# A change to a kernel

A Trainium2 kernel in raw Bass. Each change is traced through the code before it is run; then its result is given, and at the end why.

## The inputs

From the reference program:

~~~python
kernel_name = 'mk_decoder_preln_d1_seqx_r4_0d55a5'
~~~

The reference program's inputs, by name, type and shape:

~~~text
x: float32 [4, 1024, 256]
ctx_1024: float32 [4, 64, 256]
L0_attn_log_A: float32 [256, 64]
L0_attn_B_param: float32 [256, 64]
L0_attn_C_param: float32 [256, 64]
L0_attn_D_param: float32 [256]
L0_attn_log_dt: float32 [256]
L0_attn_ln_gamma: float32 [256]
L0_attn_ln_beta: float32 [256]
L0_attn_W_out: float32 [256, 256]
L0_attn_b_out: float32 [256]
L0_xattn_W_out: float32 [256, 256]
L0_xattn_b_out: float32 [256]
L0_ffn_w1_w: float32 [1024, 256]
L0_ffn_w1_s: float32 [1024]
L0_ffn_w2_w: float32 [1024, 256]
L0_ffn_w2_s: float32 [1024]
L0_ffn_h1_w: float32 [1024, 1024]
L0_ffn_h1_s: float32 [1024]
L0_ffn_h2_w: float32 [1024, 1024]
L0_ffn_h2_s: float32 [1024]
L0_ffn_w3_w: float32 [256, 1024]
L0_ffn_w3_s: float32 [256]
~~~

## The kernel

This version passes the check below. Parts that the changes do not touch are left out, as marked.

~~~python
import numpy as np
import concourse.bass as bass
from concourse import mybir
from contextlib import ExitStack
F32 = mybir.dt.float32
F32R = mybir.dt.float32r
I32 = mybir.dt.int32
ACT = mybir.ActivationFunctionType
ALU = mybir.AluOpType
AX = mybir.AxisListType
P = 128
BATCH, T, DM = 4, 1024, 256
N = 64
L = 64
CH = T // L
BC = BATCH * CH
TOK = BATCH * T
TILES = TOK // P
KEYS, HEADS, HD = 64, 16, 16
HID = 1024
BLK = 512
NBLK = TOK // BLK
TPB = BLK // P
EPS = 1e-5
DH = DM // P
HC = HID // P
OCT = 8
GRP = 16
NGRP = DM // GRP
def mixer_program(nc, ctx, a, t):
    def sb(name, shape, dt=F32):
        return ctx.enter_context(nc.sbuf_tensor(name, shape, dt))
    def sem(name):
        return ctx.enter_context(nc.semaphore(name))
    V = sb("V", [P, DM, BC])
# ... lines 36 to 65 left out
    TG = [ring[:, 1024 * k:1024 * (k + 1)] for k in range(2)]
    EE = [ring[:, 1024 * (2 + k):1024 * (3 + k)] for k in range(2)]
# ... lines 68 to 102 left out
    NW = 3 + HC
    EARLY = 5
    def tg_load(e, g, p):
        e.dma_start(TG[p][0:L, :], bass.AP(t["kr_h"], g * (GRP * L), [[1, L], [1, GRP * L]])).then_inc(T_in[p], 16)
    def al_load(e, g, p):
        e.dma_start(EE[p][0:L, :], bass.AP(t["alS_h"], g * (GRP * N), [[0, L], [1, GRP * N]])).then_inc(A_in[p], 16)
    block = ctx.enter_context(nc.Block())
    @block.sync
    def _(e):
        for v, dst in ((a["logA"], natA), (a["Bp"], natB), (a["Cp"], natC)):
            e.dma_start(dst, v.rearrange("(h p) n -> p h n", p=P)).then_inc(coef_in, 16)
        for h in range(DH):
            e.dma_start(dtc[:, h:h + 1], a["log_dt"][h * P:(h + 1) * P].rearrange("(p o) -> p o", o=1)).then_inc(coef_in, 16)
        for u in range(2):
            e.dma_start(stage[:, u, :].rearrange("p (c k) -> p c k", c=4), w1v[u]).then_inc(w_in[u], 16)
        e.dma_start(context, a["ctx"].rearrange("b s d -> s b d")).then_inc(c_in, 16)
        for row, c in ((0, P), (N, 0)):
            e.dma_start(edit[row:row + 1, 0, c:c + P], a["Dp"][c:c + P].rearrange("(o d) -> o d", o=1)).then_inc(d_in, 16)
        for k in range(TILES // 4):
            e.dma_start(xres[:, 4 * k:4 * k + 4, :], xv[k]).then_inc(x_in, 16)
        e.wait_ge(coef, 4)
        e.dma_start(alS.rearrange("(h p) n -> p h n", p=P), al3[:, 0:DH, :]).then_inc(al_st, 16)
        for v, dst in ((a["gamma"], gam), (a["beta"], bet), (a["ab"], bo)):
            e.dma_start(dst[:, :], v.partition_broadcast(P)).then_inc(bc_in, 16)
        e.wait_ge(w_t, 1)
        e.dma_start(stage[:, 0, 0:512].rearrange("p (c k) -> p c k", c=2), awv).then_inc(w_in[0], 16)
        e.wait_ge(d_add, 4)
        e.dma_start(V[N:P, P:DM, :], V[0:N, 0:P, :]).then_inc(g_moved, 16)
        for v in range(2):
            e.wait_ge(w_t, v + 2)
            e.dma_start(stage[:, (1 + v) % 2, :], h1v[v]).then_inc(w_in[(1 + v) % 2], 16)
        with e.Fori(0, HC // 2 - 1) as k:
            for q in range(2):
                e.wait_ge(w_t, 2 * k + (q + 4))
                e.dma_start(stage[:, 1 - q, :], h1v[bass.ds(2 * k + (q + 2), 1)].rearrange("a p k -> (a p) k")).then_inc(w_in[1 - q], 16)
        w2v = a["w2"].rearrange("(u c p) k -> u p c k", c=4, p=P)
        e.wait_ge(c_t, 1)
        for u in range(2):
            e.dma_start(ahead_w2[u], w2v[u]).then_inc(ahead, 16)
        e.wait_ge(al_st, 16)
        for s in kr_st:
            e.wait_ge(s, 32)
        e.wait_ge(kr_pad, 16)
        for g in range(2):
            al_load(e, g, g)
            tg_load(e, g, g)
        with e.Fori(1, NGRP // 2) as it:
            for p in range(2):
                e.wait_ge(h_ps, 4 * it + (2 * p - 2))
                al_load(e, 2 * it + p, p)
                e.wait_ge(y_ps, 4 * it + (2 * p - 2))
                tg_load(e, 2 * it + p, p)
        for v, c0, n in ((a["s1"], 0, HC), (a["s2"], HC, HC), (a["hs1"], 2 * HC, HC), (a["hs2"], 3 * HC, HC), (a["s3"], 4 * HC, DH)):
            for c in range(n):
                e.dma_start(t["scl"][:, c0 + c:c0 + c + 1], v[c * P:(c + 1) * P].rearrange("(p o) -> p o", o=1)).then_inc(scl_in, 16)
        e.wait_ge(x1_rdy, 2)
        e.dma_start(t["x1t"][:, :].rearrange("p (j d) -> p j d", j=TPB), xres[:, 0:TPB, :]).then_inc(ahead, 16)
        with e.Fori(0, NBLK // 2) as it:
            for p in range(2):
                e.wait_ge(x1_rdy, 2 * it + (p + 2))
                e.dma_start(x1v[bass.ds(2 * it + p, 1)].rearrange("a p j d -> (a p) j d"),
                            xres[:, bass.ds(8 * it + 4 * p, 4), :]).then_inc(x1_st[p], 16)
        for s in x1_st:
            e.wait_ge(s, 16 * NBLK // 2)
        e.wait_ge(ahead, 48)
        e.wait_ge(scl_in, 16 * (4 * HC + DH))
    @block.gpsimd
    def _(e):
        e.memset(ident[:, :], 0.0).then_inc(const, 1)
        e.memset(rev[:, :], 0.0).then_inc(const, 1)
        e.memset(ones[:, :], 1.0).then_inc(const, 1)
        e.memset(mhalf[:, :], -0.5).then_inc(const, 1)
        e.iota(esc[:, :], [[0, 1]], base=-L, channel_multiplier=1, allow_small_or_imprecise_dtypes=True).then_inc(const, 1)
        e.wait_ge(const, 5)
        e.affine_select(out=ident[:, :], in_=ident[:, :], compare_op=ALU.not_equal, fill=1.0, base=0,
                        pattern=[[-1, P]], channel_multiplier=1).then_inc(const, 1)
        for h in range(2):
            blk = rev[64 * h:64 * h + 64, 64 * h:64 * h + 64]
            e.wait_ge(const, 6 + h)
            e.affine_select(out=blk, in_=blk, compare_op=ALU.not_equal, fill=1.0, base=-63,
                            pattern=[[1, 64]], channel_multiplier=1).then_inc(const, 1)
        e.wait_ge(const, 8)
        e.dma_start(kr[:, DM * L:DM * L + L], rev[0:1, L:2 * L]).then_inc(kr_pad, 16)
        e.wait_ge(coef_t, 1)
        e.wait_ge(al_st, 16)
        for p in range(2):
            e.memset(EE[p][N:P, :], 0.0).then_inc(ezero, 1)
        def inverse(g):
            e.wait_ge(var_rdy, 2 * g + 2)
            e.tensor_tensor(rs[:, :, bass.ds(4 * g, 4)], sv[:, :, bass.ds(4 * g, 4)], mhalf[:, :, :], ALU.pow).then_inc(powd, 1)
        def gamma(g):
            for j in range(4):
                e.wait_ge(z_rdy, 4 * g + (j + 1))
                e.tensor_tensor(zt[:, j, :], zt[:, j, :], gam[:, :], ALU.mult).then_inc(z_g, 1)
        e.wait_ge(ezero, 2)
        inverse(0)
        e.wait_ge(bc_in, 48)
        with e.Fori(0, TILES // 4 - 1) as g:
            inverse(g + 1)
            gamma(g)
        gamma(TILES // 4 - 1)
        def mask(g, p, turn):
            e.wait_ge(T_in[p], 16 * turn)
            e.sem_inc(step_g, 1)
            v = TG[p][0:L, :].rearrange("p (d t) -> p d t", d=GRP)
            e.affine_select(out=v, in_=v, compare_op=ALU.is_ge, fill=0.0, base=L - 1,
                            pattern=[[0, GRP], [-1, L]], channel_multiplier=-1).then_inc(t_mask, 1)
        with e.Fori(0, NGRP // 2) as it:
            for p in range(2):
                mask(2 * it + p, p, it + 1)
        with e.Fori(0, NBLK // 2) as it:
            for p in range(2):
                e.wait_ge(zb_rdy, 8 * it + 4 * (p + 1))
                for j in range(4):
                    v = zb[p][:, j * DM:(j + 1) * DM]
                    e.tensor_tensor(v, v, bo[:, :], ALU.add).then_inc(zb_b, 1)
    @block.scalar
    def _(e):
# ... lines 221 to 227 left out
        def w_evac(u, dst, src):
            e.wait_ge(w_t, u + 1)
            e.activation(dst, src, ACT.Copy).then_inc(w_ev, 1)
# ... lines 231 to 235 left out
        def h1_evac(v, q):
            w_evac(3 + v, t["h1T"][:, :, bass.ds(P * v, P)], wps[1 - q][:, :].rearrange("p (k o) -> p k o", k=HC))
# ... lines 238 to 244 left out
        def row_store(u):
            e.wait_ge(k_ev, u + 1)
            c = (u + 4) % 8 * 2048
            e.dma_start(kr[0, c:c + 2048].rearrange("(q m) -> q m", q=4), ksb[0:P:32, u % 4, :]).then_inc(kr_st[u % 4], 16)
# ... lines 249 to 268 left out
        def decays(p, turn):
            e.wait_ge(A_in[p], 16 * turn)
            e.activation(EE[p][0:L, :], EE[p][0:L, :], ACT.Exp, scale=esc[:, :]).then_inc(e_rdy, 1)
        def entries(g, p):
            e.activation(TG[p][N:P, :], Vf[N:P, bass.ds(g * (GRP * L), GRP * L)], ACT.Copy).then_inc(g_cp, 1)
        def turns(it, half, last):
            for q in range(4):
                o = 4 * it + q
                e.wait_ge(y_ps, o + 1)
                e.activation(Vf[64 * half:64 * half + 64, bass.ds(o * 512 - half * (P * BC), 512)], yps[q % 2][0:L, :], ACT.Copy).then_inc(y_out, 1)
                if q % 2 == 0 and not last:
                    decays(q // 2, it + 2)
                elif not last:
                    entries(2 * it + (2 + q // 2), q // 2)
# ... lines 283 to 330 left out
        def shifts(g, q):
            e.wait_ge(powd, g + 1)
            e.scalar_tensor_tensor(ng[:, :, bass.ds(4 * g, 4)], mv4[:, q, :, 0].unsqueeze(1).to_broadcast([P, 2, 4]), -1.0,
                                   rs[:, :, bass.ds(4 * g, 4)], ALU.mult, ALU.mult).then_inc(nm_rdy, 1)
        def stats(g, q, chunks=None):
            def between(*tiles):
                if chunks is not None:
                    for j in tiles:
                        to_chunks(chunks, j)
# ... lines 340 to 410 left out
    def _(e):
# ... lines 412 to 416 left out
        def w_transposes(u, ps, srcs):
            for n, src in enumerate(srcs):
                ins = e.transpose(ps[:, n * P:(n + 1) * P], src, ident[:, :])
            ins.then_inc(w_t, 1)
        def early_unit(u):
            e.wait_ge(w_in[u % 2], 16 * (u // 2 + 1))
            if u >= 2:
                e.wait_ge(w_ev, u - 1)
            w_transposes(u, wps[u % 2], [stage[:, u % 2, n * P:(n + 1) * P] for n in range(4 if u == 2 else 8)])
# ... lines 426 to 430 left out
                c = (DH * b + h) * KEYS
                ins = e.transpose(pair[1][:, c:c + KEYS], context[:, b, h * P:(h + 1) * P], ident[0:KEYS, 0:KEYS])
        ins.then_inc(c_t, 1)
        e.wait_ge(g_row, 7)
        e.wait_ge(d_add, 4)
        for u in range(8):
            if u >= 2:
                e.wait_ge(k_ev, u - 1)
            row = 0 if u < 4 else N
            for q in range(4):
                c = u % 4 * 32 + q * 8
                ins = e.matmul(kps[u % 2][32 * q:32 * q + 32, :], ones[row:row + N, 0:32], Vf[row:row + N, c * L:(c + 8) * L], start=True, stop=True)
            ins.then_inc(k_ps, 1)
        for u in range(2, EARLY):
            early_unit(u)
        with e.Fori(0, HC // 2 - 1) as k:
            for q in range(2):
                e.wait_ge(w_in[1 - q], 16 * k + 16 * (3 + q))
                e.wait_ge(w_ev, 2 * k + (q + 4))
                w_transposes(0, wps[1 - q], [stage[:, 1 - q, n * P:(n + 1) * P] for n in range(8)])
        e.wait_ge(zt_free, TILES + 4)
        e.wait_ge(ezero, 2)
        def states(o8, q, first_wait):
            e.wait_ge(*first_wait)
            for c in range(OCT):
                rhs = V4[:, bass.ds(o8 + c, 1), :, 0:CH - 1].rearrange("p a b c -> p (a b) c")
                out = hps[q % 2][0:N, c * BC:(c + 1) * BC].rearrange("p (b c) -> p b c", b=BATCH)[:, :, 1:CH]
                k = (q % 2) * OCT + c
                ins = e.matmul(out, EE[q // 2 % 2][:, k * N:(k + 1) * N], rhs, start=True, stop=True)
            ins.then_inc(h_ps, 1)
        def outputs(o8, q):
            e.sem_inc(step_t, 1)
            for c in range(OCT):
                k = (q % 2) * OCT + c
                rhs = V[:, bass.ds(o8 + c, 1), :].rearrange("p a c -> p (a c)")
                ins = e.matmul(yps[q % 2][0:L, c * BC:(c + 1) * BC], TG[q // 2][:, k * L:(k + 1) * L], rhs, start=True, stop=True)
            ins.then_inc(y_ps, 1)
        def turn(it, last):
            for q in range(4):
                if not (last and q == 3):
                    if q % 2 == 1:
                        e.wait_ge(e_rdy, 2 * it + ((q + 1) // 2 + 1))
                    states(32 * it + OCT * (q + 1), (q + 1) % 4, (h_scan, 4 * it + (q + 2)))
                if q % 2 == 0:
                    e.wait_ge(t_mask, 2 * it + (q // 2 + 1))
                    e.wait_ge(g_cp, 2 * it + (q // 2 + 1))
                e.wait_ge(h_scan, 4 * it + (q + 3))
                if not (isinstance(it, int) and 4 * it + q < 2):
                    e.wait_ge(y_out, 4 * it + (q - 1))
                outputs(32 * it + OCT * q, q)
        e.wait_ge(e_rdy, 1)
        states(0, 0, (h_scan, 1))
        turn(0, False)
        with e.Fori(1, DM // OCT // 4 - 1) as it:
            turn(it, False)
        turn(DM // OCT // 4 - 1, True)
        def y_transposes(i):
            if i >= 2:
                e.wait_ge(y_tev, i - 1)
            for c in range(8):
                ins = e.transpose(pair[i % 2][:, c * P:(c + 1) * P], V[:, 0:P, 8 * i + c], rev[:, :])
            ins.then_inc(y_t, 1)
        def project(i):
            e.wait_ge(y_tev, i + 1)
            if i >= 2:
                e.wait_ge(x1a, i - 1)
            for j in range(TPB):
                for h in range(DH):
                    ins = e.matmul(pair[2 + i % 2][:, j * DM:(j + 1) * DM], yT[i % 2][:, h * BLK + j * P:h * BLK + (j + 1) * P],
                                   woT[:, h, :], start=(h == 0), stop=(h == DH - 1))
            ins.then_inc(pr_ps, 1)
        e.wait_ge(w_ev, NW)
        e.wait_ge(y_out, DM // OCT)
        y_transposes(0)
        for i in range(NBLK):
            if i + 1 < NBLK:
                y_transposes(i + 1)
            project(i)
def attention_ffn_program(nc, ctx, a, t):
    def sb(name, shape, dt=F32):
        return ctx.enter_context(nc.sbuf_tensor(name, shape, dt))
    def sem(name):
        return ctx.enter_context(nc.semaphore(name))
    h1 = [sb("h1hi", [P, HC, BLK], F32R), sb("h1lo", [P, HC, BLK], F32R)]
    h2 = [sb("h2hi", [P, HC, BLK], F32R), sb("h2lo", [P, HC, BLK], F32R)]
    zT = [sb("zThi", [P, DH * BLK], F32R), sb("zTlo", [P, DH * BLK], F32R)]
    w2T = sb("w2T", [P, DH, HID], F32R)
    w3T = sb("w3T", [P, HC, DM], F32R)
    xr = sb("xr", [P, TPB * DM])
    nat = sb("nat", [P, TPB, DM])
    qa = sb("qa", [P, DH, BLK])
    prob = sb("prob", [P, 2, BLK])
    pT = sb("pT", [P, 4, BLK])
    kblk = sb("kblk", [P, BLK])
    vblk = sb("vblk", [P, DM])
    xwoT = sb("xwoT", [P, DH, DM])
    xbo = sb("xbo", [P, DM])
    hmask = sb("hmask", [P, 4])
    st = sb("st2", [P, TPB, 6])
    mv = sb("mv2", [P, TPB, 2])
    lnv = sb("lnv", [P, 3, TPB])
    ve, rs, mh = lnv[:, 0, :], lnv[:, 1, :], lnv[:, 2, :]
    red = sb("red", [P, 3, 2, 8])
    bits = sb("bits", [P, P], I32)
    most = sb("most", [P, 1], I32)
    warm = sb("warm", [P, 2])
    bit_row = bits[0:1, :]
    pair, ident, scl = t["pair"], t["ident"], t["scl"]
    x1d, x2d = t["x1d"], t["x2d"]
    w1T, h1T = t["w1T"], t["h1T"]
    keysT, x1t, vb, sg = (t[n] for n in ("keysT", "x1t", "vb", "sg"))
    h2T = sb("h2T", [P, HC, HID], F32R)
    stage = [vb[:, :, :].rearrange("p a t -> p (a t)"), sg[:, :, :].rearrange("p a t -> p (a t)")]
    t_ps = [pair[3][:, 512 * k:512 * (k + 1)] for k in range(2)]
    h_ps = [pair[k // 2][:, 512 * (k % 2):512 * (k % 2) + 512] for k in range(4)]
    sc1, sc2, sch, sc3 = scl[:, 0:8], scl[:, 8:16], (scl[:, 16:24], scl[:, 24:32]), scl[:, 32:34]
    w_in = [sem("pw_in0"), sem("pw_in1")]
    names = ("pw_t", "pw_ev", "xbo_in", "mk", "k_rdy", "v_rdy2", "vb0",
             "stat2", "aggr2", "var_rdy", "rstd", "nat_rdy", "nat_t", "x1b", "sc_ps", "mx", "sub", "exped", "summed", "rcp", "p_rdy",
             "p_t", "t_ev", "av", "wo_ps", "x2a", "x2_rdy", "z_hi", "z_lo", "mm", "sg_rdy", "v_rdy", "hi", "lo", "o_ev", "o_t", "fin1", "fin",
             "x1_in", "v_in", "xr_in", "x2_st", "out_st", "step_v2", "step_s2", "raw_in", "checked", "folded", "col_st", "row_in", "flagged", "warm", "step_g2")
    S = {n: sem(n) for n in names}
    def blk_rows(d, i):
        return d.rearrange("(k j p) d -> k p j d", j=TPB, p=P)[bass.ds(i, 1)].rearrange("a p j d -> (a p) j d")
    w3v = a["w3"].rearrange("(u p) k -> u p k", p=P)
    h2v = a["h2"].rearrange("(u p) k -> u p k", p=P)
    xwv = a["xW"].rearrange("(c p) k -> p c k", p=P)
    NW = 5 + HC
    UNITS_AT = [2, 4, 6, 8, 10]
    raw_wide = [a[n].rearrange("(i p) k -> i p k", p=P) for n in ("h1", "h2")]
    raw_narrow = [a["w1"].rearrange("(i p) k -> i p k", p=P), a["w2"].rearrange("(i p) k -> i p k", p=P),
                  a["w3"].rearrange("(i r) (q k) -> i (r q) k", i=NBLK, q=4)]
    sg_flat = sg[:, :, :].rearrange("p a t -> p (a t)")
    CHECK = [10, 11, 12]
    TURN = [2, 5, 8, 11]
    SCORES_AT = [1, 3, 6]
    VALUES_AT = [6, 12]
    block = ctx.enter_context(nc.Block())
    @block.sync
    def _(e):
        def unit_load(u):
            dst = stage[u % 2]
            e.wait_ge(S["pw_t"], u - 1)
            if u == 2:
                e.dma_start(dst[:, 0:512].rearrange("p (c k) -> p c k", c=2), xwv).then_inc(w_in[u % 2], 16)
            else:
                e.dma_start(dst, w3v[u - 3] if u < 5 else h2v[u - 5]).then_inc(w_in[u % 2], 16)
        def attn_loads(j):
            if not (isinstance(j, int) and j == 0):
                e.wait_ge(S["x2_st"], 16 * j)
                e.sem_inc(S["step_s2"], 1)
                e.wait_ge(S["nat_rdy"], 8 * j)
                e.dma_start(x1t[:, :].rearrange("p (j d) -> p j d", j=TPB), blk_rows(x1d, j)).then_inc(S["x1_in"], 16)
            e.wait_ge(S["av"], 2 * j)
            seq = j // (T // BLK)
            for d in range(2):
                e.dma_start(vblk[KEYS * d:KEYS * (d + 1), :], a["ctx"][bass.ds(seq, 1)].rearrange("a s d -> (a s) d")).then_inc(S["v_in"], 16)
        def x2_store(j):
            e.wait_ge(S["x2_rdy"], j + 1)
            e.dma_start(blk_rows(x2d, j), x1t[:, :].rearrange("p (j d) -> p j d", j=TPB)).then_inc(S["x2_st"], 16)
        def res_load(i):
            e.wait_ge(S["x2_st"], 16 * i + 16)
            e.wait_ge(S["out_st"], 16 * i)
            e.dma_start(xr[:, :].rearrange("p (j d) -> p j d", j=TPB), blk_rows(x2d, i)).then_inc(S["xr_in"], 16)
        def raw_loads(i):
            for k, src in enumerate(raw_wide):
                e.wait_ge(*((S["v_rdy"], 8 * i + 8) if k == 0 else (S["checked"], 12 * i + 5)))
                e.dma_start(sg_flat, src[bass.ds(i, 1)].rearrange("a p k -> (a p) k")).then_inc(S["raw_in"], 16)
            e.wait_ge(S["checked"], 12 * i + 9)
            for k, src in enumerate(raw_narrow):
                e.dma_start(sg_flat[:, k * DM:(k + 1) * DM], src[bass.ds(i, 1)].rearrange("a p k -> (a p) k")).then_inc(S["raw_in"], 16)
        def out_store(i):
            e.wait_ge(S["fin"], i + 1)
            e.dma_start(blk_rows(a["out"].rearrange("b t d -> (b t) d"), i), xr[:, :].rearrange("p (j d) -> p j d", j=TPB)).then_inc(S["out_st"], 16)
        attn_loads(0)
        e.dma_start(xbo[:, :], a["xb"].partition_broadcast(P)).then_inc(S["xbo_in"], 16)
        for u in range(2, NW):
            unit_load(u)
        x2_store(0)
        attn_loads(1)
        with e.Fori(0, NBLK - 2) as i:
            res_load(i)
            raw_loads(i)
            x2_store(i + 1)
            attn_loads(i + 2)
            out_store(i)
        res_load(NBLK - 2)
        raw_loads(NBLK - 2)
        x2_store(NBLK - 1)
        out_store(NBLK - 2)
        res_load(NBLK - 1)
        raw_loads(NBLK - 1)
        e.wait_ge(S["folded"], 2)
        e.dma_start(t["flag_col"], most[:, :]).then_inc(S["col_st"], 16)
        e.wait_ge(S["col_st"], 16)
        e.dma_start(bit_row, t["flag_col"].rearrange("p o -> o p")).then_inc(S["row_in"], 16)
        out_store(NBLK - 1)
        e.wait_ge(S["out_st"], 16 * NBLK)
    @block.gpsimd
    def _(e):
        e.memset(hmask[:, :], 1.0).then_inc(S["mk"], 1)
        e.memset(mh, -0.5).then_inc(S["mk"], 1)
        e.wait_ge(S["mk"], 2)
        for d in range(2):
            half = hmask[64 * d:64 * d + 64, :]
            e.affine_select(out=half, in_=half, compare_op=ALU.is_ge, fill=0.0, base=0, pattern=[[-HD, 4]], channel_multiplier=1).then_inc(S["mk"], 1)
        e.wait_ge(S["mk"], 4)
        for d in range(2):
            half = hmask[64 * d:64 * d + 64, :]
            e.affine_select(out=half, in_=half, compare_op=ALU.is_ge, fill=0.0, base=HD - 1, pattern=[[HD, 4]], channel_multiplier=-1).then_inc(S["mk"], 1)
        e.wait_ge(S["mk"], 6)
        def rstd(n):
            e.wait_ge(S["var_rdy"], n + 1)
            e.tensor_tensor(rs, ve, mh, ALU.pow).then_inc(S["rstd"], 1)
        def out_bias(j):
            e.wait_ge(S["nat_rdy"], 8 * j + 4)
            for m in range(TPB):
                v = x1t[:, m * DM:(m + 1) * DM]
                e.tensor_tensor(v, v, xbo[:, :], ALU.add).then_inc(S["x1b"], 1)
        def keys(j):
            e.wait_ge(S["sc_ps"], 4 * j)
            for h in range(DH):
                src = keysT[:, bass.ds(j % NBLK // (T // BLK) * (DH * KEYS) + h * KEYS, KEYS)].unsqueeze(1).to_broadcast([P, 4, KEYS])
                e.tensor_tensor(kblk[:, h * 256:(h + 1) * 256].rearrange("p (g k) -> p g k", g=4), src,
                                hmask[:, :].unsqueeze(2).to_broadcast([P, 4, KEYS]), ALU.mult).then_inc(S["k_rdy"], 1)
        def values_clear(j):
            e.wait_ge(S["v_in"], 32 * j + 32)
            for d in range(2):
                e.wait_ge(S["v_rdy2"], 2 * j + d)
                e.sem_inc(S["step_g2"], 1)
                heads = vblk[KEYS * d:KEYS * (d + 1), :].rearrange("p (r g d) -> p r g d", g=2, d=HD)
                e.memset(heads[:, :, 1 - d, :], 0.0).then_inc(S["v_rdy2"], 1)
            e.wait_ge(S["v_rdy2"], 2 * j + 2)
        def body(i, attn):
            if attn:
                rstd(2 * i + 2)
            for m in range(HC - 2):
                e.wait_ge(S["hi"], 24 * i + (m + 1))
                e.tensor_tensor(h1[1][:, m, :], vb[:, m % 2, :], h1[0][:, m, :], ALU.subtract).then_inc(S["lo"], 1)
            if attn:
                values_clear(i + 1)
                out_bias(i + 1)
                keys(i + 2)
                rstd(2 * i + 3)
        rstd(0)
        keys(0)
        values_clear(0)
        e.wait_ge(S["xbo_in"], 16)
        out_bias(0)
        keys(1)
        rstd(1)
        with e.Fori(0, NBLK - 1) as i:
            body(i, True)
        body(NBLK - 1, False)
    @block.scalar
    def _(e):
        def w_evac(u, dst, src):
            e.wait_ge(S["pw_t"], u + 1)
            e.activation(dst, src, ACT.Copy).then_inc(S["pw_ev"], 1)
        def unit_evac(u):
            src = pair[u % 2][:, :]
            if u < 2:
                w_evac(u, w2T[:, :, 512 * u:512 * u + 512].rearrange("p k (c o) -> p c k o", c=4), src.rearrange("p (c k o) -> p c k o", c=4, k=DH))
            elif u > 2:
                dst = w3T[:, :, P * (u - 3):P * (u - 2)] if u < 5 else h2T[:, :, P * (u - 5):P * (u - 4)]
                w_evac(u, dst, src.rearrange("p (k o) -> p k o", k=HC))
            else:
                w_evac(u, xwoT[:, :, :].rearrange("p k (c o) -> p c k o", c=2), src[:, 0:512].rearrange("p (c k o) -> p c k o", c=2, k=DH))
        def table(function, n):
            e.wait_ge(S["warm"], n)
            e.activation(warm[:, 1:2], warm[:, 0:1], function).then_inc(S["warm"], 1)
        def q_evac(j):
            e.wait_ge(S["nat_t"], 2 * j + 1)
            e.activation(qa[:, :, :].rearrange("p a t -> p (a t)"), pair[3][:, :], ACT.Copy).then_inc(S["t_ev"], 1)
        def exp(j, u, n):
            table(ACT.Exp, n)
            e.wait_ge(S["sub"], 4 * j + (u + 1))
            e.activation(prob[:, :, :], prob[:, :, :], ACT.Exp, scale=HD ** -0.5).then_inc(S["exped"], 1)
# ... lines 709 to 715 left out
        def av_evac(j, h):
            e.wait_ge(S["av"], 2 * j + (h + 1))
            e.activation(qa[:, h, :], t_ps[h], ACT.Copy).then_inc(S["t_ev"], 1)
        def z_evac(j):
            e.wait_ge(S["nat_t"], 2 * j + 2)
            e.activation(zT[0][:, :], pair[3][:, :], ACT.Copy).then_inc(S["z_hi"], 1)
        def gated(i, attn):
            for m in range(HC + 1):
                if attn and m == 5:
                    q_evac(i + 1)
                if m < HC:
# ... lines 727 to 732 left out
        def hidden(i, s):
            dst = h2 if s < HC else h1
            m = s % HC
            sc = sch[s // HC][:, m:m + 1]
            e.wait_ge(S["mm"], 26 * i + (HC + s + 1))
            e.wait_ge(S["lo"], 24 * i + (HC + s - 1))
            e.activation(vb[:, s % 2, :], h_ps[s % 4], ACT.Gelu, scale=sc)
            e.activation(dst[0][:, m, :], h_ps[s % 4], ACT.Gelu, scale=sc).then_inc(S["hi"], 1)
        def out_evac(i, m):
            e.wait_ge(S["mm"], 26 * i + (25 + m))
            e.wait_ge(S["checked"], 12 * i + 13)
            e.activation(sg[:, m, :], h_ps[m], ACT.Copy, scale=sc3[:, m:m + 1]).then_inc(S["o_ev"], 1)
        def body(i, attn):
            j = i + 1
            turns = 9 * i + 4
            table(ACT.Silu, turns)
            gated(i, attn)
            if attn:
                exp(j, 0, turns + 1)
            table(ACT.Gelu, turns + (2 if attn else 1))
            for s in range(2 * HC):
                hidden(i, s)
                if attn and s in TURN:
                    u = TURN.index(s)
                    turn_evac(j, u)
                    if u < 3:
                        exp(j, u + 1, turns + (2 * u + 3))
                        table(ACT.Gelu, turns + (2 * u + 4))
                if attn and s in VALUES_AT:
                    av_evac(j, VALUES_AT.index(s))
            out_evac(i, 0)
            if attn:
                z_evac(j)
            out_evac(i, 1)
        for u in range(UNITS_AT[0]):
            unit_evac(u)
        q_evac(0)
        e.wait_ge(S["vb0"], 1)
        for u in range(4):
            exp(0, u, u)
            unit_evac(UNITS_AT[u])
            if u == 2:
                av_evac(0, 0)
            for w in range(UNITS_AT[u] + 1, UNITS_AT[u + 1]):
                unit_evac(w)
            turn_evac(0, u)
        av_evac(0, 1)
        for w in range(UNITS_AT[4], NW):
            unit_evac(w)
        z_evac(0)
        with e.Fori(0, NBLK - 1) as i:
            body(i, True)
        body(NBLK - 1, False)
    @block.vector
    def _(e):
        e.memset(bits[:, :], 0).then_inc(S["checked"], 1)
        e.memset(warm[:, :], 0.0).then_inc(S["vb0"], 1)
        def stats(n):
            for m in range(TPB):
                e.bn_stats(st[:, m, :], x1t[:, m * DM:(m + 1) * DM]).then_inc(S["stat2"], 1)
            e.wait_ge(S["stat2"], 4 * n + 4)
            e.wait_ge(S["nat_rdy"], 4 * n)
            e.sem_inc(S["step_v2"], 1)
            for m in range(TPB):
                e.bn_aggr(mv[:, m, :], st[:, m, :]).then_inc(S["aggr2"], 1)
            e.wait_ge(S["aggr2"], 4 * n + 4)
            e.tensor_scalar_add(ve, mv[:, :, 1], EPS).then_inc(S["var_rdy"], 1)
        def normed(n):
            e.wait_ge(S["rstd"], n + 1)
            e.wait_ge(S["nat_t"], n)
            for m in range(TPB):
                e.tensor_scalar(nat[:, m, :], x1t[:, m * DM:(m + 1) * DM], mv[:, m, 0:1], rs[:, m:m + 1], ALU.subtract, ALU.mult).then_inc(S["nat_rdy"], 1)
        def pairwise(v):
            return v.rearrange("p b (h k) -> p b h k", h=8)
        s4 = pair[2][:, :].rearrange("p (b h k) -> p b h k", b=2, h=8)
        p4 = pairwise(prob[:, :, :])
        def spread(k):
            return red[:, k, :, :].unsqueeze(3).to_broadcast([P, 2, 8, KEYS])
        def maxima(j, u):
            e.wait_ge(S["sc_ps"], 4 * j + (u + 1))
            e.tensor_reduce(red[:, 0, :, :], s4, AX.X, ALU.max).then_inc(S["mx"], 1)
        def shifted(j, u):
            e.wait_ge(S["mx"], 4 * j + (u + 1))
            if u > 0:
                e.wait_ge(S["p_t"], 4 * j + u)
            e.tensor_tensor(p4, s4, spread(0), ALU.subtract).then_inc(S["sub"], 1)
        def normalised(j, u):
            e.wait_ge(S["exped"], 4 * j + (u + 1))
            e.tensor_reduce(red[:, 1, :, :], p4, AX.X, ALU.add).then_inc(S["summed"], 1)
            e.wait_ge(S["summed"], 4 * j + (u + 1))
            e.reciprocal(red[:, 2, :, :], red[:, 1, :, :]).then_inc(S["rcp"], 1)
            e.wait_ge(S["rcp"], 4 * j + (u + 1))
            e.tensor_tensor(p4, p4, spread(2), ALU.mult).then_inc(S["p_rdy"], 1)
        def residual(j):
            e.wait_ge(S["wo_ps"], j + 1)
            e.wait_ge(S["x1b"], 4 * j + 4)
            e.tensor_tensor(x1t[:, :], pair[3][:, :], x1t[:, :], ALU.add).then_inc(S["x2_rdy"], 1)
            e.wait_ge(S["x2_rdy"], j + 1)
        def z_lo(j):
            e.wait_ge(S["z_hi"], j + 1)
            e.tensor_tensor(zT[1][:, :], pair[3][:, :], zT[0][:, :], ALU.subtract).then_inc(S["z_lo"], 1)
        def low(i, n, dst):
            e.wait_ge(S["hi"], 24 * i + (n + 1))
            e.tensor_tensor(dst[1][:, n % HC, :], vb[:, n % 2, :], dst[0][:, n % HC, :], ALU.subtract).then_inc(S["lo"], 1)
        def checked(i, k):
            e.wait_ge(S["raw_in"], 80 * i + (16, 32, 80)[k])
            raw = sg_flat.bitcast(I32)
            folds = ((0, 512, 512), (0, 256, 256), (0, P, P)) if k < 2 else ((0, DM, DM), (0, 2 * DM, DM), (0, P, P))
            for n, (to, other, width) in enumerate(folds):
                e.wait_ge(S["checked"], 12 * i + (4 * k + n + 1))
                e.tensor_tensor(raw[:, to:to + width], raw[:, to:to + width], raw[:, other:other + width], ALU.bitwise_or).then_inc(S["checked"], 1)
            e.wait_ge(S["checked"], 12 * i + (4 * k + 4))
            e.tensor_tensor(bits[:, :], bits[:, :], raw[:, 0:P], ALU.bitwise_or).then_inc(S["checked"], 1)
        def body(i, attn):
            j = i + 1
            if attn:
                e.wait_ge(S["x1_in"], 16 * j)
                stats(2 * j)
            for m in range(HC):
                e.wait_ge(S["sg_rdy"], 8 * i + (m + 1))
                e.wait_ge(S["lo"], 24 * i + max(m - 1, 0))
                e.scalar_tensor_tensor(vb[:, m % 2, :], pair[m % 2][:, 512:1024], sc2[:, m:m + 1], sg[:, m % 2, :],
                                       ALU.mult, ALU.mult).then_inc(S["v_rdy"], 1)
                if m == HC - 1:
                    e.wait_ge(S["lo"], 24 * i + m - 1)
                    low(i, m - 1, h1)
                    low(i, m, h1)
                if attn and m == 1:
                    normed(2 * j)
            if attn:
                maxima(j, 0)
                shifted(j, 0)
            for s in range(2 * HC):
                low(i, HC + s, h2 if s < HC else h1)
                if attn and s in TURN and s != TURN[3]:
                    shifted(j, TURN.index(s) + 1)
                if attn and s + 1 in TURN and s + 1 != TURN[3]:
                    maxima(j, TURN.index(s + 1) + 1)
                if attn and s + 2 in TURN:
                    normalised(j, TURN.index(s + 2))
                if attn and s == 13:
                    residual(j)
                    stats(2 * j + 1)
                if attn and s == 14:
                    normed(2 * j + 1)
                if s in CHECK:
                    checked(i, CHECK.index(s))
            if attn:
                z_lo(j)
            else:
                e.wait_ge(S["checked"], 12 * NBLK + 1)
                e.tensor_scalar(bits[:, :], bits[:, :], 0xFFF, None, ALU.bitwise_and).then_inc(S["folded"], 1)
                e.wait_ge(S["folded"], 1)
                e.tensor_reduce(most[:, :], bits[:, :], AX.X, ALU.max).then_inc(S["folded"], 1)
                e.wait_ge(S["row_in"], 16)
                e.tensor_reduce(t["flag"][:, :], bit_row, AX.X, ALU.max).then_inc(S["flagged"], 1)
            e.wait_ge(S["o_t"], i + 1)
            e.wait_ge(S["xr_in"], 16 * i + 16)
            e.tensor_tensor(xr[:, :], pair[2][:, :], xr[:, :], ALU.add).then_inc(S["fin"], 1)
        stats(0)
        normed(0)
        maxima(0, 0)
        for u in range(4):
            shifted(0, u)
            normalised(0, u)
            if u < 3:
                maxima(0, u + 1)
        residual(0)
        stats(1)
        normed(1)
        z_lo(0)
        with e.Fori(0, NBLK - 1) as i:
            body(i, True)
        body(NBLK - 1, False)
    @block.tensor
    def _(e):
        def unit_turn(u):
            if u >= 2:
                e.wait_ge(w_in[u % 2], 16 * (u // 2))
                e.wait_ge(S["pw_ev"], u - 1)
            for n in range(HC if u != 2 else 4):
                ins = e.transpose(pair[u % 2][:, n * P:(n + 1) * P], stage[u % 2][:, n * P:(n + 1) * P], ident[:, :])
            ins.then_inc(S["pw_t"], 1)
        def turn_nat(n):
            e.wait_ge(S["nat_rdy"], 4 * n + 4)
            for k in range(DH):
                for m in range(TPB):
                    ins = e.transpose(pair[3][:, k * BLK + m * P:k * BLK + (m + 1) * P], nat[:, m, k * P:(k + 1) * P], ident[:, :])
            ins.then_inc(S["nat_t"], 1)
        def turn_q(j):
            e.wait_ge(S["z_lo"], j)
            turn_nat(2 * j)
        def turn_z(j):
            e.wait_ge(S["x2_rdy"], j + 1)
            turn_nat(2 * j + 1)
        def scores(j, u):
            if u == 0:
                e.wait_ge(S["t_ev"], 7 * j + 1)
                e.wait_ge(S["k_rdy"], 2 * j + 2)
                if not isinstance(j, int):
                    e.wait_ge(S["fin"], j - 1)
            else:
                e.wait_ge(S["sub"], 4 * j + u)
            h = u // 2
            for b in range(2):
                tile = 2 * (u % 2) + b
                for g in range(2):
                    ins = e.matmul(pair[2][:, g * BLK + b * 256:g * BLK + (b + 1) * 256], qa[64 * g:64 * g + 64, h, tile * P:(tile + 1) * P],
                                   kblk[64 * g:64 * g + 64, h * 256:(h + 1) * 256], start=True, stop=True)
            ins.then_inc(S["sc_ps"], 1)
        def turn_p(j, u):
            e.wait_ge(S["p_rdy"], 4 * j + (u + 1))
            e.wait_ge(S["t_ev"], 7 * j + (1 + u + u // 2))
            for b in range(2):
                for r in range(4):
                    c = b * 256 + r % 2 * P
                    ins = e.transpose(pair[3][:, b * BLK + r * P:b * BLK + (r + 1) * P], prob[:, r // 2, c:c + P], ident[:, :])
            ins.then_inc(S["p_t"], 1)
        def values(j, h):
            if h == 0:
                e.wait_ge(S["v_rdy2"], 2 * j + 2)
            e.wait_ge(S["t_ev"], 7 * j + (3 if h == 0 else 6))
            for r in range(4):
                c = (4 * h + r) * 32
                ins = e.matmul(t_ps[h][32 * r:32 * r + 32, :], vblk[:, c:c + 32], pT[:, r, :], start=True, stop=True)
            ins.then_inc(S["av"], 1)
        def project(j):
            e.wait_ge(S["t_ev"], 7 * j + 7)
            for m in range(TPB):
                for k in range(DH):
                    ins = e.matmul(pair[3][:, m * DM:(m + 1) * DM], qa[:, k, m * P:(m + 1) * P], xwoT[:, k, :], start=(k == 0), stop=(k == DH - 1))
            ins.then_inc(S["wo_ps"], 1)
        def gated(i, m):
            if m == 0:
                e.wait_ge(S["z_lo"], i + 1)
                e.wait_ge(S["o_ev"], 2 * i)
            elif m >= 2:
                e.wait_ge(S["v_rdy"], 8 * i + (m - 1))
            for g, w in enumerate((w1T, w2T)):
                for k in range(DH):
                    for part in range(2):
                        ins = e.matmul(pair[m % 2][:, 512 * g:512 * g + 512], w[:, k, m * P:(m + 1) * P], zT[part][:, k * BLK:(k + 1) * BLK],
                                       start=(k == 0 and part == 0), stop=(k == DH - 1 and part == 1))
            ins.then_inc(S["mm"], 1)
        def product(i, s, w, src, bank):
            m = s % HC
            for k in range(HC):
                if m == 0:
                    e.wait_ge(S["lo"], 24 * i + (HC * (s // HC) + k + 1))
                for part in range(2):
                    ins = e.matmul(bank, w[:, k, m * P:(m + 1) * P], src[part][:, k, :],
                                   start=(k == 0 and part == 0), stop=(k == HC - 1 and part == 1))
            ins.then_inc(S["mm"], 1)
        def hidden(i, s):
            if s < 2:
                e.wait_ge(S["v_rdy"], 8 * i + 7)
            elif s < 4:
                e.wait_ge(S["v_rdy"], 8 * i + 8)
            else:
                e.wait_ge(S["hi"], 24 * i + (HC + s - 3))
            product(i, s, h1T if s < HC else h2T, h1 if s < HC else h2, h_ps[s % 4])
        def last(i, m):
            e.wait_ge(S["hi"], 24 * i + (21 + m))
            product(i, 16 + m, w3T, h1, h_ps[m])
        def turn_out(i):
            for k in range(DH):
                e.wait_ge(S["o_ev"], 2 * i + (k + 1))
                for m in range(TPB):
                    ins = e.transpose(pair[2][:, m * DM + k * P:m * DM + (k + 1) * P], sg[:, k, m * P:(m + 1) * P], ident[:, :])
            ins.then_inc(S["o_t"], 1)
        def body(i, attn):
            j = i + 1
            for m in range(HC):
                gated(i, m)
                if attn and m == 3:
                    turn_q(j)
                if attn and m == 6:
                    scores(j, 0)
            for s in range(2 * HC):
                hidden(i, s)
                if attn and s in TURN:
                    turn_p(j, TURN.index(s))
                if attn and s in SCORES_AT:
                    scores(j, SCORES_AT.index(s) + 1)
                if attn and s in VALUES_AT:
                    values(j, VALUES_AT.index(s))
                if attn and s == 13:
                    project(j)
            last(i, 0)
            if attn:
                turn_z(j)
            last(i, 1)
            turn_out(i)
        for u in range(UNITS_AT[0]):
            unit_turn(u)
        turn_q(0)
        scores(0, 0)
        for u in range(4):
            unit_turn(UNITS_AT[u])
            if u == 2:
                values(0, 0)
            if u < 3:
                scores(0, u + 1)
            for w in range(UNITS_AT[u] + 1, UNITS_AT[u + 1]):
                unit_turn(w)
            turn_p(0, u)
        values(0, 1)
        e.wait_ge(S["pw_ev"], 3)
        project(0)
        for w in range(UNITS_AT[4], NW):
            unit_turn(w)
        turn_z(0)
        e.wait_ge(S["pw_ev"], NW)
        with e.Fori(0, NBLK - 1) as i:
            body(i, True)
        body(NBLK - 1, False)
def exact_weights_program(nc, ctx, a, t):
    def sb(name, shape, dt=F32):
        return ctx.enter_context(nc.sbuf_tensor(name, shape, dt))
    def sem(name):
        return ctx.enter_context(nc.semaphore(name))
    turned = {"w1": sb("w1X", [P, DH, HID]), "w2": sb("w2X", [P, DH, HID]), "w3": sb("w3X", [P, HC, DM]),
              "h1": sb("h1X", [P, HC, HID]), "h2": sb("h2X", [P, HC, HID])}
    stage = [sb("stageX0", [P, 1024]), sb("stageX1", [P, 1024])]
    ha = sb("haX", [P, HC, BLK])
    hb = sb("hbX", [P, HC, BLK])
    zT = sb("zTX", [P, DH * BLK])
    xt = sb("xtX", [P, TPB * DM])
    nat = sb("natX", [P, TPB, DM])
    sg = sb("sgX", [P, 2, BLK])
    st = sb("stX", [P, TPB, 6])
    mv = sb("mvX", [P, TPB, 2])
    lnv = sb("lnvX", [P, 3, TPB])
    ve, rs, mh = lnv[:, 0, :], lnv[:, 1, :], lnv[:, 2, :]
    pair, ident, scl = t["pair"], t["ident"], t["scl"]
    h_ps = [pair[k // 2][:, 512 * (k % 2):512 * (k % 2) + 512] for k in range(4)]
    sc1, sc2, sch, sc3 = scl[:, 0:8], scl[:, 8:16], (scl[:, 16:24], scl[:, 24:32]), scl[:, 32:34]
    w_in = [sem("xw_in0"), sem("xw_in1")]
    w_t, w_ev, x_in, half, stat, aggr, var_rdy, rstd, nat_rdy, nat_t, z_rdy = (sem("x" + n) for n in (
        "w_t", "w_ev", "x_in", "half", "stat", "aggr", "var_rdy", "rstd", "nat_rdy", "nat_t", "z_rdy"))
    mm, sg_rdy, gate_rdy, act_rdy, o_ev, o_t, fin, out_st, step_v, step_t = (sem("x" + n) for n in (
        "mm", "sg_rdy", "gate_rdy", "act_rdy", "o_ev", "o_t", "fin", "out_st", "step_v", "step_t"))
    def rows(d, i):
        return d.rearrange("(k j p) d -> k p j d", j=TPB, p=P)[bass.ds(i, 1)].rearrange("a p j d -> (a p) j d")
    xt3 = xt[:, :].rearrange("p (j d) -> p j d", j=TPB)
    natural = {n: a[n].rearrange("(u c p) k -> u p c k", c=4, p=P) for n in ("w1", "w2")}
    natural.update({n: a[n].rearrange("(u p) k -> u p k", p=P) for n in ("w3", "h1", "h2")})
    NARROW, WIDE = (("w1", 0), ("w2", 2), ("w3", 4)), (("h1", 6), ("h2", 6 + HC))
    block = ctx.enter_context(nc.Block())
    def needed(e):
        return e.value_load(t["flag"][0:1, 0:1], min_val=0, max_val=0xFFF) > 0
    @block.sync
    def _(e):
        with e.If(needed(e)):
            for n, base in NARROW:
                for u in range(2):
                    if base > 0:
                        e.wait_ge(w_t, base + u - 1)
                    dst = stage[u][:, :].rearrange("p (c k) -> p c k", c=4) if n != "w3" else stage[u][:, :]
                    e.dma_start(dst, natural[n][u]).then_inc(w_in[u], 16)
            for n, base in WIDE:
                with e.Fori(0, HC // 2) as k:
                    for q in range(2):
                        e.wait_ge(w_t, 2 * k + (base + q - 1))
                        e.dma_start(stage[q][:, :], natural[n][bass.ds(2 * k + q, 1)].rearrange("a p k -> (a p) k")).then_inc(w_in[q], 16)
            with e.Fori(0, NBLK) as i:
                e.wait_ge(out_st, 16 * i)
                e.dma_start(xt3, rows(t["x2d"], i)).then_inc(x_in, 16)
                e.wait_ge(fin, i + 1)
                e.dma_start(rows(a["out"].rearrange("b t d -> (b t) d"), i), xt3).then_inc(out_st, 16)
            e.wait_ge(out_st, 16 * NBLK)
    @block.gpsimd
    def _(e):
        with e.If(needed(e)):
            e.memset(mh, -0.5).then_inc(half, 1)
            e.wait_ge(half, 1)
            with e.Fori(0, NBLK) as i:
                e.wait_ge(var_rdy, i + 1)
                e.tensor_tensor(rs, ve, mh, ALU.pow).then_inc(rstd, 1)
    @block.scalar
    def _(e):
        with e.If(needed(e)):
            for n, base in NARROW:
                for u in range(2):
                    e.wait_ge(w_t, base + u + 1)
                    if n == "w3":
                        e.activation(turned[n][:, :, P * u:P * (u + 1)], pair[u][:, :].rearrange("p (k o) -> p k o", k=HC), ACT.Copy).then_inc(w_ev, 1)
                    else:
                        e.activation(turned[n][:, :, 512 * u:512 * u + 512].rearrange("p k (c o) -> p c k o", c=4),
                                     pair[u][:, :].rearrange("p (c k o) -> p c k o", c=4, k=DH), ACT.Copy).then_inc(w_ev, 1)
            for n, base in WIDE:
                with e.Fori(0, HC // 2) as k:
                    for q in range(2):
                        e.wait_ge(w_t, 2 * k + (base + q + 1))
                        e.activation(turned[n][:, :, bass.ds(2 * P * k + P * q, P)], pair[q][:, :].rearrange("p (k o) -> p k o", k=HC), ACT.Copy).then_inc(w_ev, 1)
            with e.Fori(0, NBLK) as i:
                e.wait_ge(nat_t, i + 1)
                e.activation(zT[:, :], pair[3][:, :], ACT.Copy).then_inc(z_rdy, 1)
                for m in range(HC):
                    e.wait_ge(mm, 26 * i + (m + 1))
                    e.wait_ge(gate_rdy, 8 * i + max(m - 1, 0))
                    e.activation(sg[:, m % 2, :], pair[m % 2][:, 0:512], ACT.Silu, scale=sc1[:, m:m + 1]).then_inc(sg_rdy, 1)
                for s in range(2 * HC):
                    m = s % HC
                    e.wait_ge(mm, 26 * i + (HC + s + 1))
                    e.activation((hb if s < HC else ha)[:, m, :], h_ps[s % 4], ACT.Gelu, scale=sch[s // HC][:, m:m + 1]).then_inc(act_rdy, 1)
                for m in range(DH):
                    e.wait_ge(mm, 26 * i + (25 + m))
                    e.activation(sg[:, m, :], h_ps[m], ACT.Copy, scale=sc3[:, m:m + 1]).then_inc(o_ev, 1)
    @block.vector
    def _(e):
        with e.If(needed(e)):
            with e.Fori(0, NBLK) as i:
                e.wait_ge(x_in, 16 * i + 16)
                for m in range(TPB):
                    e.bn_stats(st[:, m, :], xt[:, m * DM:(m + 1) * DM]).then_inc(stat, 1)
                e.wait_ge(stat, 4 * i + 4)
                e.sem_inc(step_v, 1)
                for m in range(TPB):
                    e.bn_aggr(mv[:, m, :], st[:, m, :]).then_inc(aggr, 1)
                e.wait_ge(aggr, 4 * i + 4)
                e.tensor_scalar_add(ve, mv[:, :, 1], EPS).then_inc(var_rdy, 1)
                e.wait_ge(rstd, i + 1)
                for m in range(TPB):
                    e.tensor_scalar(nat[:, m, :], xt[:, m * DM:(m + 1) * DM], mv[:, m, 0:1], rs[:, m:m + 1], ALU.subtract, ALU.mult).then_inc(nat_rdy, 1)
                for m in range(HC):
                    e.wait_ge(sg_rdy, 8 * i + (m + 1))
                    e.scalar_tensor_tensor(ha[:, m, :], pair[m % 2][:, 512:1024], sc2[:, m:m + 1], sg[:, m % 2, :], ALU.mult, ALU.mult).then_inc(gate_rdy, 1)
                e.wait_ge(o_t, i + 1)
                e.tensor_tensor(xt[:, :], pair[1][:, :], xt[:, :], ALU.add).then_inc(fin, 1)
    @block.tensor
    def _(e):
        with e.If(needed(e)):
            for n, base in NARROW:
                for u in range(2):
                    e.wait_ge(w_in[u], 8 * base + 16)
                    if base > 0:
                        e.wait_ge(w_ev, base + u - 1)
                    for c in range(HC):
                        ins = e.transpose(pair[u][:, c * P:(c + 1) * P], stage[u][:, c * P:(c + 1) * P], ident[:, :])
                    ins.then_inc(w_t, 1)
            for n, base in WIDE:
                with e.Fori(0, HC // 2) as k:
                    for q in range(2):
                        e.wait_ge(w_in[q], 16 * k + (8 * base + 16))
                        e.wait_ge(w_ev, 2 * k + (base + q - 1))
                        for c in range(HC):
                            ins = e.transpose(pair[q][:, c * P:(c + 1) * P], stage[q][:, c * P:(c + 1) * P], ident[:, :])
                        ins.then_inc(w_t, 1)
            e.wait_ge(w_ev, 6 + 2 * HC)
            def product(w, src, m, chunks, bank):
                for k in range(chunks):
                    ins = e.matmul(bank, w[:, k, m * P:(m + 1) * P], src(k), start=(k == 0), stop=(k == chunks - 1))
                return ins
            with e.Fori(0, NBLK) as i:
                e.wait_ge(nat_rdy, 4 * i + 4)
                for k in range(DH):
                    for m in range(TPB):
                        ins = e.transpose(pair[3][:, k * BLK + m * P:k * BLK + (m + 1) * P], nat[:, m, k * P:(k + 1) * P], ident[:, :])
                ins.then_inc(nat_t, 1)
                for m in range(HC):
                    if m == 0:
                        e.wait_ge(z_rdy, i + 1)
                        e.wait_ge(o_ev, 2 * i)
                    elif m == 1:
                        e.wait_ge(fin, i)
                    else:
                        e.wait_ge(gate_rdy, 8 * i + (m - 1))
                    for g, n in enumerate(("w1", "w2")):
                        ins = product(turned[n], lambda k: zT[:, k * BLK:(k + 1) * BLK], m, DH, pair[m % 2][:, 512 * g:512 * g + 512])
                    ins.then_inc(mm, 1)
                for s in range(2 * HC):
                    if s == 0:
                        e.wait_ge(gate_rdy, 8 * i + 8)
                    elif s == HC:
                        e.wait_ge(act_rdy, 16 * i + HC)
                    elif s >= 4:
                        e.wait_ge(act_rdy, 16 * i + (s - 3))
                    src = ha if s < HC else hb
                    product(turned["h1" if s < HC else "h2"], lambda k: src[:, k, :], s % HC, HC, h_ps[s % 4]).then_inc(mm, 1)
                for m in range(DH):
                    e.wait_ge(act_rdy, 16 * i + 2 * HC)
                    product(turned["w3"], lambda k: ha[:, k, :], m, HC, h_ps[m]).then_inc(mm, 1)
                e.wait_ge(o_ev, 2 * i + 2)
                for m in range(TPB):
                    for k in range(DH):
                        ins = e.transpose(pair[1][:, m * DM + k * P:m * DM + (k + 1) * P], sg[:, k, m * P:(m + 1) * P], ident[:, :])
                ins.then_inc(o_t, 1)
def decoder_layer(nc, a):
    with ExitStack() as ctx:
        t = {}
        t["ident"] = ctx.enter_context(nc.sbuf_tensor("ident", [P, P], F32))
        t["scl"] = ctx.enter_context(nc.sbuf_tensor("scl", [P, 4 * HC + DH], F32))
        t["pair"] = [ctx.enter_context(nc.psum_tensor(f"pair{k}", [P, 1024], F32)) for k in range(4)]
        t["flag"] = ctx.enter_context(nc.sbuf_tensor("flag", [1, 1], I32))
        kr_h = nc.dram_tensor("kernel_rows", [1, DM * L + L], F32, kind="Internal")
        al_h = nc.dram_tensor("alpha_rows", [DM, N], F32, kind="Internal")
        t["kr_h"], t["kr"], t["alS_h"], t["alS"] = kr_h, kr_h.ap(), al_h, al_h.ap()
        t["flag_col"] = nc.dram_tensor("flag_column", [P, 1], I32, kind="Internal").ap()
        t["x1d"] = nc.dram_tensor("x1_rows", [TOK, DM], F32, kind="Internal").ap()
        t["x2d"] = nc.dram_tensor("x2_rows", [TOK, DM], F32, kind="Internal").ap()
        with ExitStack() as shared:
            t["w1T"] = shared.enter_context(nc.sbuf_tensor("w1T", [P, DH, HID], F32R))
            t["h1T"] = shared.enter_context(nc.sbuf_tensor("h1T", [P, HC, HID], F32R))
            t["keysT"] = shared.enter_context(nc.sbuf_tensor("keysT", [P, BATCH * DH * KEYS], F32))
            t["x1t"] = shared.enter_context(nc.sbuf_tensor("x1t", [P, TPB * DM], F32))
            t["vb"] = shared.enter_context(nc.sbuf_tensor("vbuf", [P, 2, BLK], F32))
            t["sg"] = shared.enter_context(nc.sbuf_tensor("sg", [P, 2, BLK], F32))
# ... lines 1241 to 1246 left out
_NAMES = {"x": "x", "ctx_1024": "ctx", "L0_attn_log_A": "logA", "L0_attn_B_param": "Bp", "L0_attn_C_param": "Cp",
# ... lines 1248 to 1251 left out
def kernel(**inputs):
# ... lines 1253 to 1256 left out
    for name, short in _NAMES.items():
        v = np.ascontiguousarray(inputs[name])
        arrays[f"in_{short}"] = v
        aps[short] = nc.dram_tensor(f"in_{short}", v.shape, mybir.dt.from_np(v.dtype), kind="ExternalInput").ap()
    aps["out"] = nc.dram_tensor("out", (BATCH, T, DM), F32, kind="ExternalOutput").ap()
# ... lines 1262 to 1265 left out
~~~

## The check

Each version is built for the chip and then run in the instruction-level simulator with its race detector on. The run must end, and the outputs must be finite and agree with the reference within bounds. A version can fail by a data race, a semaphore race, a deadlock, NaN or inf, wrong values, a read of memory that it has not written, or a refusal by the build. The simulator fills memory that was never written with NaN and refuses most reads of bytes that still belong to an earlier tile.

## Change 1, to the kernel above

~~~diff
--- before.py
+++ after.py
@@ -563,8 +563,7 @@
     sg_flat = sg[:, :, :].rearrange("p a t -> p (a t)")
     CHECK = [10, 11, 12]
     TURN = [2, 5, 8, 11]
-    SCORES_AT = [1, 3, 6]
-    VALUES_AT = [6, 12]
+    VALUES_AT = [8, 12]
     block = ctx.enter_context(nc.Block())
     @block.sync
     def _(e):
@@ -865,9 +864,8 @@
             for s in range(2 * HC):
                 low(i, HC + s, h2 if s < HC else h1)
                 if attn and s in TURN and s != TURN[3]:
+                    maxima(j, TURN.index(s) + 1)
                     shifted(j, TURN.index(s) + 1)
-                if attn and s + 1 in TURN and s + 1 != TURN[3]:
-                    maxima(j, TURN.index(s + 1) + 1)
                 if attn and s + 2 in TURN:
                     normalised(j, TURN.index(s + 2))
                 if attn and s == 13:
@@ -1012,8 +1010,8 @@
                 hidden(i, s)
                 if attn and s in TURN:
                     turn_p(j, TURN.index(s))
-                if attn and s in SCORES_AT:
-                    scores(j, SCORES_AT.index(s) + 1)
+                if attn and s in TURN and s != TURN[3]:
+                    scores(j, TURN.index(s) + 1)
                 if attn and s in VALUES_AT:
                     values(j, VALUES_AT.index(s))
                 if attn and s == 13:
~~~

### Trace

1. The diff, hunk by hunk.
 - Constants: `SCORES_AT = [1, 3, 6]` goes and `VALUES_AT` becomes `[8, 12]`. `VALUES_AT` places `av_evac` on scalar and `values` on tensor, touching `av`, `t_ev`, `qa`, `pT` and `pair[3]`.
 - Vector `body`: `maxima(j, u+1)` moves from s=1,4,7 to s=2,5,8, just before `shifted(j, u+1)`. It touches `red`, `pair[2]`, `mx` and `sc_ps`.
 - Tensor `body`: `scores(j, u+1)` moves from s=1,3,6 to s=2,5,8, after `turn_p(j, u)`. It touches `pair[2]` and `sc_ps`.

2. Names. Are there leftover uses of `SCORES_AT`? Its only uses were in the tensor body, and both are replaced. `TURN.index(s) + 1` gives 1, 2, 3 for s=2, 5, 8. The build sees no missing name.

3. Does the moved scores/maxima pair close at s=2, with i=0, j=1?
 - Vector ran `shifted(1,0)` before the loop, so `sub`=5. `normalised(1,0)` at s=0 gives `p_rdy`=5.
 - Tensor at s=2: `turn_p(1,0)` needs `p_rdy` 5 and `t_ev` 8, the latter from `q_evac(1)`. It sets `p_t`=5. Then `scores(1,1)` waits `sub` 5 and sets `sc_ps`=6.
 - Vector `maxima(1,1)` waits `sc_ps` 6, and `shifted(1,1)` waits `mx` 6 and `p_t` 5, then sets `sub`=6. Scalar `exp(1,1)` waits `sub` 6, and `normalised(1,1)` at s=3 follows.
 - This round closes.

4. Is `red[:, 0]` overwritten while `shifted` still reads it? `maxima(j,u+1)` waits for `sc_ps`, and `scores(j,u+1)` waited `sub` 4j+u+1, which is the completion of `shifted(j,u)`. The same wait keeps the write of `pair[2]` behind its last reader. Ordered.

5. Middle trip, s=5. `turn_p(1,1)` waits `p_rdy` 6 (from s=3) and `t_ev` 7+2=9. `scores(1,2)` then waits `sub` 6. Vector's `maxima(1,2)` and `shifted(1,2)` follow, scalar's `exp(1,2)` follows `sub` 7, and `normalised(1,2)` at s=6 gives `p_rdy`=7. Closed.

6. Now the `t_ev` ledger for one j. `turn_p(j,u)` waits `7 * j + (1 + u + u // 2)`: 1, 2, 4, 5 for u=0..3. `values` waits 3 and 6, and `project` waits 7. The seven increments are therefore `q_evac`, turn 0, turn 1, av 0, turn 2, turn 3, av 1. The prologue agrees: at u==2 tensor calls `values(0, 0)` before `turn_p(0, 2)`, and scalar calls `av_evac(0, 0)` before `turn_evac(0, 2)`. The old `VALUES_AT[0]`=6 put values 0 between turns at 5 and 8.

7. What happens at s=8 with `VALUES_AT[0]`=8?
 - Tensor order after `hidden(i,8)`: `turn_p(1,2)`, `scores(1,3)`, `values(1,0)`. `turn_p(1,2)` waits `t_ev` >= 7+4 = 11.
 - Scalar has done `q_evac(1)` (8), turn 0 (9) and turn 1 (10), so `t_ev` stands at 10.
 - Scalar at s=8, after `hidden`: `turn_evac(j, 2)` comes first, and only then `av_evac(j, 0)`.
 - The eleventh increment must come from one of these. `av_evac(1,0)` waits `av` 2j+1 = 3, which `values(1,0)` sets, and that sits behind the blocked `turn_p(1,2)`.

8. Could `turn_evac(1,2)` supply the increment? Its body is left out, so its wait is not printed. Its job is to evacuate the transposes of `turn_p(j,u)` from `pair[3]` into `pT`, and `p_t` is incremented once per `turn_p`. The count of seven fits one `t_ev` increment per call. With a wait on `p_t` 4j+3, it needs `turn_p(1,2)`, which needs `turn_evac(1,2)` or a later scalar instruction: a closed cycle. Were no wait there at all, it would copy stale `pair[3]` and overwrite `pT` before `values(1,0)` read it, which is broken in another way.

9. Does another engine break the cycle? Vector at s=8 stops in `maxima(1,3)` waiting `sc_ps` 8 from `scores(1,3)`, queued behind the same `turn_p`. Sync and gpsimd never increment `t_ev`. Nothing feeds it.

10. Is anything met earlier? The prologue is untouched, and s=0..7 of i=0 closes by steps 3 to 5. `qa[:, 1]`, read by `scores(1,2)`, is written only by `av_evac(j,1)` at s=12. `values(j,1)` at 12 is unchanged. No earlier fault is seen.

11. Weighing. The score and maxima moves are sound. Moving values 0 to the turn-2 slot places it behind a turn whose `t_ev` threshold includes its evacuation. On every schedule the first `Fori` trip should stop at s=8, with tensor on `t_ev` 11 and scalar in `turn_evac(1,2)`. The forecast is a deadlock; the sole reservation is the unseen `turn_evac` wait.

Verdict before the run: it deadlocks (chance of passing: 2 in 100).

### Result

The version deadlocked.

~~~text
DeadlockException: Deadlock detected!
simulate(): machine quiescent with 38 timeline(s) still parked — deadlock:
  core 0 I-2478: parked on SemWait { wait: SyncWait { sync_type: semaphore, id: 211, ant_name: Some("checked"), wait_mode: sem_ge_reg, wait_value: None, wait_reg: Some("SP_tmp_2475") }, receive_overhead_ns: 0 }
  core 0 I-2977: parked on SemWait { wait: SyncWait { sync_type: semaphore, id: 186, ant_name: Some("p_t"), wait_mode: sem_ge_reg, wait_value: None, wait_reg: Some("Activation_tmp_2944") }, receive_overhead_ns: 4 }
  core 0 I-3459: parked on SemWait { wait: SyncWait { sync_type: semaphore, id: 179, ant_name: Some("sc_ps"), wait_mode: sem_ge_reg, wait_value: None, wait_reg: Some("DVE_tmp_3456") }, receive_overhead_ns: 7 }
  core 0 I-4299: parked on SemWait { wait: SyncWait { sync_type: semaphore, id: 187, ant_name: Some("t_ev"), wait_mode: sem_ge_reg, wait_value: None, wait_reg: Some("PE_tmp_4296") }, receive_overhead_ns: 29 }
[cut]
~~~

## Trying a fix

Step 7 found it: PE's `t_ev` wait is `turn_p(1,2)`. Activation's `p_t` wait is likely the unprinted one of step 8, DVE's `sc_ps` wait step 9's. A repair must put `values(j,0)` and `av_evac(j,0)` after slot 5 and before slot 8.

~~~diff
--- before.py
+++ after.py
@@ -564,5 +564,5 @@
     CHECK = [10, 11, 12]
     TURN = [2, 5, 8, 11]
-    VALUES_AT = [8, 12]
+    VALUES_AT = [7, 12]
     block = ctx.enter_context(nc.Block())
     @block.sync
~~~

At slot 7 `values(1,0)` needs `t_ev` 10, which the turn at slot 5 supplies; `av_evac(1,0)` then makes 11 before `turn_p(1,2)`. The moved scores and maxima stay. `scores(j,1)` has read `qa[:, 0]` before it is overwritten, and `scores(j,3)` precedes the slot 12 write of `qa[:, 1]`. The remaining risk is a second fault at slots 8 to 12, which the stop at slot 8 would have hidden; the counts there close. Chance of passing: 95 in 100.

The patched version passed the check.

The run confirms that slot 7 clears the deadlock and that slots 8 to 12 hide no second fault in the simulator; the patched version was not run on a chip. The patch cures the fault and gives up only the first value slot at 8. "Must put … after slot 5" is too strict: by the printed order, slot 5 itself would also do, as would swapping the stages within slot 8 on both engines. The supply from the slot 5 turn is a likely reading of the left-out `turn_evac`.

## Why change 1 failed

The deciding rule comes from the code: the thresholds `7 * j + (1 + u + u // 2)` fix value evacuation 0 before turn 2, on engines whose instructions follow program order. Before the change, `VALUES_AT[0]` lay between the slots of turns 1 and 2, and that kept the order. A chip (not run) would hang too: the cyclic waits are in the code, and the Trainium skill's page on debugging hangs lists unsatisfiable waits as a cause.

The trace in hindsight. The forecast was right, and step 7 decided it with the ledger of step 6. Step 10 is false in saying `qa[:, 1]` is "written only by `av_evac(j,1)` at s=12": `q_evac(j)` writes all of `qa[:, :, :]`, both halves, and that is the data `scores(1,2)` reads. The later overwrite at s=12 comes after `scores(1,3)`, so the finding stands. Step 8 rested on the left-out `turn_evac`. The message supports its first reading, so the alternative of a stale copy falls away. The patched version keeps the moved scores and maxima, in line with steps 3 to 5.

To carry over. When a stage is moved in a pipeline whose engines share one cumulative semaphore, list the increments in each engine's program order and check that those needed for each threshold can all happen without the waiting instruction having run. Two stages placed at the same step still run in a fixed order within it.
